# A change to a kernel

A Trainium2 kernel in raw Bass. Each change is traced through the code before it is run; then its result is given, and at the end why.

## The inputs

From the reference program:

~~~python
kernel_name = 'mk_gnn_preln_d1_gnn_r32_9343e1'
~~~

The reference program's inputs, by name, type and shape:

~~~text
x: float32 [3125, 128]
src: int32 [53125]
dst: int32 [53125]
L0_gnn_enc_W: float32 [3, 128, 128]
L0_gnn_enc_b: float32 [3, 128]
L0_gnn_conv_W: float32 [9, 128, 128]
L0_gnn_conv_att_src: float32 [9, 128]
L0_gnn_conv_att_dst: float32 [9, 128]
L0_gnn_conv_b: float32 [9, 128]
L0_gnn_dec_W: float32 [3, 128, 128]
L0_gnn_dec_b: float32 [3, 128]
~~~

## The kernel

This version passes the check below. Parts that the changes do not touch are left out, as marked.

~~~python
# ... lines 1 to 5 stand in the diff
U32 = mybir.dt.uint32
I16 = mybir.dt.int16
BF16 = mybir.dt.bfloat16
ALU = mybir.AluOpType
ACT = mybir.ActivationFunctionType
AX = mybir.AxisListType.X
NODES, FEAT, EDGES, LAYERS = 3125, 128, 53125, 9
SLOPE, LN_EPS, SOFTMAX_EPS = 0.2, 1e-5, 1e-16
LANES = 125
TILES = NODES // LANES
CHUNKS = 5
PER = TILES // CHUNKS
WIDE = PER * LANES
GRAIN = 25
ROWS = EDGES // GRAIN
ROWS_PER_LANE = ROWS // LANES
EDGES_PER_LANE = EDGES // LANES
# ... lines 23 to 26 left out
HALF = 80
WINDOW = 512
FETCHED = WINDOW - BLOCK
PASSES = WINDOW // 128
# ... lines 31 to 37 stand in the diff
    packed_d = nc.dram_tensor("packed_d", [EDGES + FETCHED], I32, kind="Internal").ap()
    firsts_d = nc.dram_tensor("firsts_d", [ROWS], F32, kind="Internal").ap()
    windows_d = nc.dram_tensor("windows_d", [ROWS, FETCHED], I32, kind="Internal").ap()
    counts_d = nc.dram_tensor("counts_d", [LANES, TILES, BLOCKS * BLOCK], F32, kind="Internal").ap()
    overlapping = bass.AP(tensor=packed_d.tensor, offset=0, ap=[[GRAIN, ROWS], [1, FETCHED]])
    top = ExitStack()
    with top:
        def sb(name, shape, dt=F32, stack=top):
            return stack.enter_context(nc.sbuf_tensor(name, shape, dt))
        def sem(name):
            return top.enter_context(nc.semaphore(name))
        ident = sb("ident", [128, 128])
# ... lines 50 to 52 left out
        psum = top.enter_context(nc.psum_tensor("psum", [128, 8, 512], F32))
        resident = ExitStack()
        with resident:
            counts = sb("counts", [LANES, TILES, NODES], I16, resident)
            build_counts(nc, src, dst, conv_W, att_src, att_dst, packed_d, firsts_d, windows_d,
                         overlapping, counts, ident, att_cols, whole, whole_ready, psum, sem)
# ... lines 59 to 66 left out
def build_counts(nc, src, dst, conv_W, att_src, att_dst, packed_d, firsts_d, windows_d,
                 overlapping, counts, ident, att_cols, whole, whole_ready, psum, sem):
    scope = ExitStack()
    with scope:
        def sb(name, shape, dt=F32):
            return scope.enter_context(nc.sbuf_tensor(name, shape, dt))
# ... lines 73 to 79 left out
        base = sb("base", [HALF, 2])
# ... lines 81 to 107 left out
        step = sem("dve_step")
# ... lines 109 to 280 left out
def build_counts_of_any(nc, src, dst, counts_d, whole, whole_ready, psum, sem):
    scope = ExitStack()
    with scope:
        def sb(name, shape, dt=F32):
            return scope.enter_context(nc.sbuf_tensor("any_" + name, shape, dt))
        COLUMNS = EDGES_PER_LANE + TILES
# ... lines 287 to 300 left out
        step = sem("dve_step")
# ... lines 302 to 376 left out
        def _(act):
            def one_block(b):
# ... lines 379 to 381 left out
                nc.scalar.activation(block_counts[:, :, :].rearrange("p t i -> p i t"),
                                     psum[0:LANES, 4, 0:CODES].rearrange("p (i t) -> p i t", t=TILES),
                                     ACT.Copy, scale=2.0, bias=-1.0).then_inc(block_copied, 1)
# ... lines 385 to 388 left out
def network(nc, x, enc_W, enc_b, conv_W, conv_b, dec_W, dec_b, out, counts, counts_d, ident, att_cols,
            whole, whole_ready, psum, sem):
    scope = ExitStack()
    with scope:
        streamed = counts is None
        when = 0 if streamed else 1
        def sb(name, shape, dt=F32):
            return scope.enter_context(nc.sbuf_tensor("any_" + name if streamed else name, shape, dt))
        hidden = sb("hidden", [128, 2, TILES, FEAT + 1])
        al = sb("al", [LANES, 2, TILES, 2])
        al_tiny = sb("al_tiny", [LANES, 2, TILES])
        al_minus = sb("al_minus", [LANES, 2, TILES])
# ... lines 401 to 407 stand in the diff
        peak = sb("peak", [LANES, PER])
        z_col = sb("z_col", [LANES, PER])
        row_cols = sb("row_cols", [LANES, 2, PER])
        denom = sb("denom", [LANES, PER])
        conv_bias = sb("conv_bias", [128, LAYERS])
# ... lines 413 to 421 left out
        x_chunk = spare[0:LANES, 384:384 + PER * FEAT]
        result = spare[0:LANES, 1024:1024 + PER * FEAT]
        dec_row = spare[0:1, 1664:1664 + FEAT]
        one_row = spare[0:1, 1800:1800 + LANES]
        if streamed:
            max_tile = sb("max_tile", [LANES, WIDE])
            weigh_tile = sb("weigh_tile", [LANES, WIDE])
            max_tile_in = sem("max_tile_in")
            weigh_tile_in = sem("weigh_tile_in")
# ... lines 431 to 434 left out
        x_again = sem("x_again")
        stored = sem("stored")
        ones_set = sem("ones_set")
# ... lines 438 to 440 left out
        nodes_ready = sem("nodes_ready")
# ... lines 442 to 444 left out
        dense_copied = sem("dense_copied")
        hidden_mm = sem("hidden_mm")
# ... lines 447 to 453 stand in the diff
        cols_ready = sem("cols_ready")
        rows_spread = sem("rows_spread")
        rows_ready = sem("rows_ready")
        distance_ready = sem("distance_ready")
# ... lines 458 to 460 left out
        weight_ready = sem("weight_ready")
        tile_used = sem("tile_used")
        denom_step = sem("denom_step")
        denom_ready = sem("denom_ready")
# ... lines 465 to 485 stand in the diff
            with taken(sp, whole, whole_ready, when):
                for c in range(CHUNKS):
                    sp.dma_start(x_all[:, PER * c:PER * (c + 1), :],
                                 x[node_rows(c), :].rearrange("(t p) f -> p t f", p=LANES)).then_inc(x_in[c], 16)
                sp.dma_start(enc_w, enc_W.rearrange("k i n -> i k n")).then_inc(consts_in, 16)
# ... lines 491 to 552 stand in the diff
            with taken(dve, whole, whole_ready, when):
                ln = [0]
                def link(ins):
# ... lines 556 to 562 stand in the diff
                    link(last)
                    for i in range(PER):
                        last = nc.vector.bn_aggr(moments[:, i, :], stats[:, i, :])
                    link(last)
# ... lines 567 to 575 left out
                    for i in range(PER):
                        last = nc.vector.tensor_scalar(node_major[:, i, :], x_all[:, PER * c + i, :], moments[:, i, 0:1],
# ... lines 578 to 608 stand in the diff
                    nc.vector.tensor_scalar(row_cols[:, 0, :], peak[:, :], HUGE, None, ALU.mult).then_inc(col_step, 1)
                    dve.wait_ge(col_step, 5 * g + 3)
                    nc.vector.tensor_tensor(z_col[:, :], row_cols[:, 0, :], al_d, ALU.add).then_inc(col_step, 1)
                    dve.wait_ge(col_step, 5 * g + 4)
                    nc.vector.tensor_scalar(z_col[:, :], z_col[:, :], 0.0, (1 - SLOPE) / SLOPE, ALU.max, ALU.mult).then_inc(col_step, 1)
                    dve.wait_ge(col_step, 5 * g + 5)
                    nc.vector.tensor_tensor(z_col[:, :], z_col[:, :], row_cols[:, 0, :], ALU.add).then_inc(col_done, 1)
# ... lines 616 to 630 stand in the diff
                        dve.wait_ge(weigh_tile_in, 16 * (TILES * g + t) + 16)
# ... lines 632 to 644 stand in the diff
                    nc.vector.reciprocal(denom[:, :], denom[:, :]).then_inc(denom_ready, 1)
                def add_x(c):
# ... lines 647 to 692 stand in the diff
                def dense(w, copied):
                    copied()
                    nc.tensor.matmul(psum[:, FINISH, 0:4 * LANES], w, feat_major[:, 0:4 * LANES], start=True, stop=True)
                    nc.tensor.matmul(psum[:, FINISH + 1, 0:LANES], w, feat_major[:, 4 * LANES:WIDE], start=True, stop=True).then_inc(dense_ready, 1)
                def make_hidden(f, k, first, frees_ring=False):
                    if first:
                        pe.wait_ge(weights_in, 32 * k + 32)
                    for i in range(PER):
                        at = (FEAT + 2) * (i % 3)
                        last = nc.tensor.matmul(psum[0:LANES, FINISH + i // 3, at:at + FEAT + 2], feat_major[:, LANES * i:LANES * (i + 1)],
                                                weights[:, :], start=True, stop=True)
                        if i == 0 and frees_ring:
                            last.then_inc(tile_used, TILES // CHUNKS)
                    last.then_inc(hidden_mm, 1)
                pe.wait_ge(consts_in, 64)
                for c in range(CHUNKS):
                    turn_nodes(c)
                    dense(enc_w[:, 0, :], lambda: pe.wait_ge(feats_ready, c + 1))
                    dense(enc_w[:, 1, :], lambda: pe.wait_ge(dense_copied, 3 * c + 1))
                    dense(enc_w[:, 2, :], lambda: pe.wait_ge(dense_copied, 3 * c + 2))
# ... lines 713 to 726 stand in the diff
                                                   ident[0:LANES, 0:LANES])
# ... lines 728 to 752 stand in the diff
                    yield first
                    yield lambda: dense(dec_w[:, 1, :], lambda: pe.wait_ge(dense_copied, 3 * CHUNKS + 2 * c + 1))
                    def logits():
                        pe.wait_ge(dense_copied, 3 * CHUNKS + 2 * c + 2)
                        pe.wait_ge(ones_set, 3)
                        for i in range(PER):
                            at = psum[0:LANES, FINISH + i // 4, FEAT * (i % 4):FEAT * (i % 4 + 1)]
                            nc.tensor.matmul(at, feat_major[:, LANES * i:LANES * (i + 1)], dec_w[:, 2, :], start=i % 4 == 0, stop=False,
                                             skip_group_check=True)
# ... lines 762 to 797 stand in the diff
                def copy_feats(f, bias):
                    act.wait_ge(nodes_turned, f + 1)
                    nc.scalar.activation(feat_major[:, 0:4 * LANES], psum[:, FINISH, 0:4 * LANES], ACT.Relu, bias=bias)
                    nc.scalar.activation(feat_major[:, 4 * LANES:WIDE], psum[:, FINISH + 1, 0:LANES], ACT.Relu, bias=bias).then_inc(feats_ready, 1)
                def copy_dense(number, func, bias):
# ... lines 803 to 812 stand in the diff
                        nc.scalar.activation(al_k[:, tiles, :], fresh(i, FEAT, FEAT + 2), ACT.Copy).then_inc(al_ready, 1)
                    for i, n in ((0, 3), (1, 2)):
                        tiles = slice(PER * c + 3 * i, PER * c + 3 * i + n)
                        last = nc.scalar.activation(hidden_k[:, tiles, 0:FEAT], fresh(i, 0, FEAT), ACT.Copy)
                    last.then_inc(hidden_ready, 1)
                    act.wait_ge(al_ready, 2 * f + 2)
                    own = slice(PER * c, PER * (c + 1))
                    nc.scalar.mul(tiny_k[:, own], al_k[:, own, 0], TINY)
                    nc.scalar.mul(minus_k[:, own], al_k[:, own, 0], -1.0)
                    nc.scalar.mul(fifth_k[:, own], al_k[:, own, 0], SLOPE).then_inc(al_scaled, 1)
                act.wait_ge(consts_in, 64)
                for c in range(CHUNKS):
                    act.wait_ge(variance_ready, c + 1)
                    nc.scalar.activation(spread[:, 1, :], spread[:, 0, :], ACT.Sqrt).then_inc(root_ready, 1)
# ... lines 827 to 868 stand in the diff
                        act.wait_ge(hidden_mm, LAYERS * CHUNKS + c + 1)
                        act.wait_ge(dec_in, 32)
                        if c:
                            act.wait_ge(stored, 16 * c)
# ... lines 873 to 918 stand in the diff
    return slice(WIDE * c, WIDE * (c + 1))
_INS = ["x", "src", "dst", "L0_gnn_enc_W", "L0_gnn_enc_b", "L0_gnn_conv_W", "L0_gnn_conv_att_src",
        "L0_gnn_conv_att_dst", "L0_gnn_conv_b", "L0_gnn_dec_W", "L0_gnn_dec_b"]
def kernel(**inputs):
    import numpy as _np
# ... lines 924 to 928 left out
    for name in _INS:
        a = _np.ascontiguousarray(inputs[name])
        arrays[f"in_{name}"] = a
        args.append(nc.dram_tensor(f"in_{name}", a.shape, _mybir.dt.from_np(a.dtype), kind="ExternalInput").ap())
    args.append(nc.dram_tensor("out_0", (NODES, FEAT), F32, kind="ExternalOutput").ap())
# ... lines 934 to 937 left out
~~~

## The check

Each version is built for the chip and then run in the instruction-level simulator with its race detector on. The run must end, and the outputs must be finite and agree with the reference within bounds. A version can fail by a data race, a semaphore race, a deadlock, NaN or inf, wrong values, a read of memory that it has not written, or a refusal by the build. The simulator fills memory that was never written with NaN and refuses most reads of bytes that still belong to an earlier tile. The race detector takes semaphore waits and drains, with what follows from them, as order. Queue order serves between TensorE's matmuls and transposes, except in the row-tile case below; on another engine it does not order a compute instruction's write after an earlier compute instruction's read, whatever the distance. It also counts as data races, when nothing orders them, two engines on one PSUM bank and 32-partition quadrant, reads included; two matmuls from different row tiles of one tiling mode into one bank and quadrant; and two Pool instructions in which different Q7 cores both read or both write the same 16 partitions, the cores being counted from each operand's start partition. A wait on an engine's compute instruction covers its earlier compute instructions. Most reads of SBUF or PSUM bytes last written under another tensor's name are refused, padding included.

## Change 1, to the kernel above

~~~diff
--- before.py
+++ after.py
@@ -1,5 +1,6 @@
 import concourse.bass as bass
 from concourse import mybir
+from collections import namedtuple
 from contextlib import ExitStack
 F32 = mybir.dt.float32
 I32 = mybir.dt.int32
@@ -31,7 +32,9 @@
 CODES = BLOCK * TILES
 SHIFT = 12
 NOWHERE = (1 << SHIFT) - 1
-RING = 4
+RING = 5
+LEAD = 3
+SLOTS = TILES * CHUNKS
 TINY = 2.0 ** -64
 HUGE = 2.0 ** 64
 def gat_program(nc, x, src, dst, enc_W, enc_b, conv_W, att_src, att_dst, conv_b, dec_W, dec_b, out):
@@ -401,7 +404,7 @@
         al_fifth = sb("al_fifth", [LANES, 2, TILES])
         ring = sb("ring", [128, RING, WIDE])
         rows = sb("rows", [LANES, 2, 2 * WIDE])
-        largest = sb("largest", [LANES, WIDE])
+        largest = sb("largest", [LANES, 2, WIDE])
         node_major = sb("node_major", [LANES, PER, FEAT])
         feat_major = sb("feat_major", [128, WIDE])
         weights = sb("layer_weights", [128, FEAT + 2])
@@ -447,7 +450,7 @@
         hidden_ready = sem("hidden_ready")
         al_ready = sem("al_ready")
         al_scaled = sem("al_scaled")
-        maxed = sem("maxed")
+        maxed = [sem("maxed_even"), sem("maxed_odd")]
         largest_turned = sem("largest_turned")
         col_step = sem("col_step")
         col_done = sem("col_done")
@@ -465,21 +468,38 @@
         sigmoid_ready = sem("sigmoid_ready")
         result_ready = sem("result_ready")
         block = scope.enter_context(nc.Block())
-        SUMS, FINISH, START = 0, 2, 4
+        SUMS, FINISH, START = 0, 4, 5
         PER_BANK = 512 // LANES
         def piece(bank, i, n=LANES):
             return psum[0:n, bank + i // PER_BANK, LANES * (i % PER_BANK):LANES * (i % PER_BANK) + LANES]
-        def sums(i, a=0, b=FEAT + 1):
+        def sums(even_odd, i, a=0, b=FEAT + 1):
             at = (FEAT + 1) * (i % 3)
-            return psum[0:LANES, SUMS + i // 3, at + a:at + b]
+            return psum[0:LANES, SUMS + 2 * even_odd + i // 3, at + a:at + b]
         def fresh(i, a, b):
             n = 3 - i
             return psum[0:LANES, FINISH + i, 0:n * (FEAT + 2)].rearrange("p (t f) -> p t f", f=FEAT + 2)[:, :, a:b]
-        def when_max_runs(own):
-            return [list(range(own * s // 20, own * (s + 1) // 20)) if s < 20 else [] for s in range(TILES)]
-        def max_plan(more, last_layer):
-            return when_max_runs(TILES if more else 20 if not last_layer else 0)
-        AFTER = 20
+        HELD_BACK = PER
+        EARLY = TILES - HELD_BACK
+        def maxima(ahead, c, first=0, end=TILES):
+            return [(ahead, c, t) for t in range(first, end)]
+        def in_slots(last_layer):
+            own = maxima(0, 1, EARLY) + maxima(0, 2) + maxima(0, 3) + maxima(0, 4)
+            done = TILES * (CHUNKS - 1) - 8
+            slots = [[] for _ in range(SLOTS)]
+            for k, m in enumerate(own):
+                slots[k * done // len(own)].append(m)
+            if not last_layer:
+                for k, m in enumerate(maxima(1, 0, 0, EARLY)):
+                    slots[done + k * (SLOTS - 1 - done) // EARLY].append(m)
+            return slots
+        AT_END = [maxima(1, 1, 0, 2), maxima(1, 1, 2, 11), maxima(1, 0, EARLY), maxima(1, 1, 11, 14), maxima(1, 1, 14, EARLY)]
+        BEFORE_LAYERS = [m for c in range(CHUNKS) for to in (0, 1) for m in maxima(0, to, PER * c, PER * c + PER) if (to, c) != (1, CHUNKS - 1)]
+        DENOMINATORS, DIVIDE, TURN_NODES, FINISH_EVERY, ADD_X = 0, 1, 3, 3, 15
+        TURN_MAX, COLUMNS, SPREAD, ROWS = 16, 17, 19, 20
+        def maxed_at(l, m):
+            ahead, c, t = m
+            k = following(l) if ahead else l
+            return maxed[parity(k, c)], TILES * alike_before(k, c) + t + 1
         node_rows = lambda c: slice(c * WIDE, (c + 1) * WIDE)
         @block.sync
         def _(sp):
@@ -491,62 +511,68 @@
                 sp.dma_start(enc_bias[:, :], enc_b.rearrange("k f -> f k"), allow_slow_non_contiguous=True).then_inc(consts_in, 16)
                 sp.dma_start(dec_bias[:, :], dec_b.rearrange("k f -> f k"), allow_slow_non_contiguous=True).then_inc(consts_in, 16)
                 sp.dma_start(conv_bias[:, :], conv_b.rearrange("k f -> f k"), allow_slow_non_contiguous=True).then_inc(consts_in, 16)
-                def load_tile(tile, loaded, used, l, c, t):
-                    n = TILES * (CHUNKS * l + c) + t
-                    if not (isinstance(n, int) and n == 0):
-                        sp.wait_ge(used, n)
+                def load_tile(tile, loaded, used, count, c, t):
+                    sp.wait_ge(used, count)
                     sp.dma_start(tile[:, :], counts_d[:, t, chunk_columns(c)]).then_inc(loaded, 16)
-                def load_max(l, c, t):
-                    load_tile(max_tile, max_tile_in, maxed, l, c, t)
-                def stream_step(l, c):
-                    more, last_layer = c < CHUNKS - 1, isinstance(l, int) and l == LAYERS - 1
-                    for t, maxima in enumerate(max_plan(more, last_layer)):
-                        load_tile(weigh_tile, weigh_tile_in, weight_ready, l, c, t)
-                        for a in maxima:
-                            load_max(*((l, c + 1) if more else (l + 1, 0)), a)
-                    if not more and not last_layer:
-                        for a in range(20, TILES):
-                            load_max(l + 1, 0, a)
+                def load_maxima(l, these, before):
+                    for m in these:
+                        used, count = maxed_at(l, before) if before else (ones_set, 1)
+                        load_tile(max_tile, max_tile_in, used, count, m[1], m[2])
+                        before = m
+                    return before
+                def stream_layer(l):
+                    last_layer = isinstance(l.number, int)
+                    before = (0, 1, EARLY - 1)
+                    for slot, these in enumerate(in_slots(last_layer)):
+                        load_tile(weigh_tile, weigh_tile_in, tile_used, TILES + SLOTS * l.number + slot, *divmod(slot, TILES))
+                        before = load_maxima(l, these, before)
+                        if last_layer and slot % TILES == TILES - 1:
+                            c = slot // TILES
+                            if c:
+                                store_result(c - 1)
+                            load_x(c)
+                    if not last_layer:
+                        load_maxima(l, sum(AT_END, []), before)
                 def load_weights(k):
                     at = slice(k, k + 1) if isinstance(k, int) else bass.ds(k, 1)
                     sp.dma_start(weights[:, 0:FEAT], conv_W[at, :, :].rearrange("l k n -> (l k) n")).then_inc(weights_in, 16)
                     sp.dma_start(weights[:, FEAT:FEAT + 2], att_cols[:, at, :].rearrange("p l a -> p (l a)")).then_inc(weights_in, 16)
+                def load_x(c):
+                    sp.dma_start(x_chunk.rearrange("p (t f) -> p t f", f=FEAT),
+                                 x[node_rows(c), :].rearrange("(t p) f -> p t f", p=LANES)).then_inc(x_again, 16)
+                def store_result(c):
+                    sp.wait_ge(result_ready, c + 1)
+                    sp.dma_start(out[node_rows(c), :].rearrange("(t p) f -> p t f", p=LANES),
+                                 result.rearrange("p (t f) -> p t f", f=FEAT)).then_inc(stored, 16)
                 load_weights(0)
                 if streamed:
-                    for t in range(TILES):
-                        load_max(0, 0, t)
-                def layer(l):
-                    sp.wait_ge(hidden_mm, CHUNKS * l + CHUNKS)
-                    load_weights(l + 1)
-                    if streamed:
-                        for c in range(CHUNKS):
-                            stream_step(l, c)
-                layer(0)
-                with sp.Fori(1, LAYERS - 1) as l:
-                    layer(l)
-                sp.wait_ge(tile_used, TILES * CHUNKS * (LAYERS - 1) + TILES)
+                    load_maxima(FIRST, BEFORE_LAYERS, None)
+                with sp.Fori(0, LAYERS // 2) as pair:
+                    for second in range(2):
+                        l = Layer(2 * pair + second, second, pair)
+                        sp.wait_ge(hidden_mm, CHUNKS * l.number + CHUNKS)
+                        load_weights(l.number + 1)
+                        if streamed:
+                            stream_layer(l)
+                sp.wait_ge(tile_used, SLOTS * (LAYERS - 1) + TILES)
                 sp.wait_ge(hidden_ready, CHUNKS * LAYERS)
                 sp.dma_start(dec_w, dec_W.rearrange("k i n -> i k n")).then_inc(dec_in, 16)
                 sp.dma_start(dec_row, dec_b[2:3, :]).then_inc(dec_in, 16)
-                for c in range(CHUNKS):
-                    if streamed:
-                        stream_step(LAYERS - 1, c)
-                    if c:
-                        sp.wait_ge(result_ready, c)
-                        sp.dma_start(out[node_rows(c - 1), :].rearrange("(t p) f -> p t f", p=LANES),
-                                     result.rearrange("p (t f) -> p t f", f=FEAT)).then_inc(stored, 16)
-                    sp.dma_start(x_chunk.rearrange("p (t f) -> p t f", f=FEAT),
-                                 x[node_rows(c), :].rearrange("(t p) f -> p t f", p=LANES)).then_inc(x_again, 16)
-                sp.wait_ge(result_ready, CHUNKS)
-                sp.dma_start(out[node_rows(CHUNKS - 1), :].rearrange("(t p) f -> p t f", p=LANES),
-                             result.rearrange("p (t f) -> p t f", f=FEAT)).then_inc(stored, 16)
+                if streamed:
+                    stream_layer(LAST)
+                else:
+                    load_x(0)
+                    for c in range(1, CHUNKS):
+                        store_result(c - 1)
+                        load_x(c)
+                store_result(CHUNKS - 1)
                 sp.wait_ge(stored, 16 * CHUNKS)
         @block.gpsimd
         def _(pool):
             with taken(pool, whole, whole_ready, when):
                 nc.gpsimd.memset(hidden[:, 0, :, FEAT:FEAT + 1], 1.0).then_inc(ones_set, 1)
                 nc.gpsimd.memset(hidden[:, 1, :, FEAT:FEAT + 1], 1.0).then_inc(ones_set, 1)
-                pool.wait_ge(tile_used, TILES * CHUNKS * (LAYERS - 1) + TILES)
+                pool.wait_ge(tile_used, SLOTS * (LAYERS - 1) + TILES)
                 nc.gpsimd.memset(one_row, 1.0).then_inc(ones_set, 1)
         @block.vector
         def _(dve):
@@ -556,7 +582,7 @@
                     ln[0] += 1
                     ins.then_inc(ln_step, 1)
                     dve.wait_ge(ln_step, ln[0])
-                for c in range(CHUNKS):
+                def normalise(c):
                     dve.wait_ge(x_in[c], 16)
                     for i in range(PER):
                         last = nc.vector.bn_stats(stats[:, i, :], x_all[:, PER * c + i, :])
@@ -578,31 +604,37 @@
                                                        spread[:, 1, i:i + 1], ALU.subtract, ALU.mult)
                     last.then_inc(nodes_ready, 1)
                     dve.wait_ge(nodes_ready, c + 1)
-                def take_max(l, c, t):
-                    g, par = l * CHUNKS + c, l % 2
-                    if t == 0 and not (isinstance(g, int) and g == 0):
-                        dve.wait_ge(largest_turned, g)
+                maxima_taken = [0]
+                def take_max(l, m, layers_before=None):
+                    ahead, c, t = m
+                    k = following(l) if ahead else l
+                    first_of_all = layers_before is None
+                    if t == 0 and not first_of_all:
+                        dve.wait_ge(largest_turned, step_number(k, c) - 1)
                     if t % PER == 0:
-                        dve.wait_ge(al_scaled, CHUNKS * l + t // PER + 1)
+                        dve.wait_ge(al_scaled, CHUNKS * k.number + t // PER + 1)
                     if streamed:
-                        dve.wait_ge(max_tile_in, 16 * (TILES * g + t) + 16)
+                        number = maxima_taken[0] if first_of_all else len(BEFORE_LAYERS) + SLOTS * l.number + maxima_taken[0]
+                        dve.wait_ge(max_tile_in, 16 * number + 16)
+                    maxima_taken[0] += 1
                     code = max_tile[:, :] if streamed else counts[:, t, chunk_columns(c)]
+                    own, al_s = largest[:, parity(k, c), :], al_tiny[:, k.second, t:t + 1]
+                    done, count = maxed_at(l, m)
                     if t == 0:
-                        ins = nc.vector.tensor_scalar(largest[:, :], code, tile_column(al_tiny, par, t), None, ALU.min)
+                        ins = nc.vector.tensor_scalar(own, code, al_s, None, ALU.min)
                     else:
-                        dve.wait_ge(maxed, TILES * g + t)
-                        ins = nc.vector.scalar_tensor_tensor(out=largest[:, :], in0=code, scalar=tile_column(al_tiny, par, t),
-                                                             in1=largest[:, :], op0=ALU.min, op1=ALU.max)
-                    ins.then_inc(maxed, 1)
+                        dve.wait_ge(done, count - 1)
+                        ins = nc.vector.scalar_tensor_tensor(out=own, in0=code, scalar=al_s, in1=own, op0=ALU.min, op1=ALU.max)
+                    ins.then_inc(done, 1)
                 def columns(l, c):
-                    g, par = l * CHUNKS + c, l % 2
+                    g = step_number(l, c)
                     first = isinstance(g, int) and g == 0
                     dve.wait_ge(largest_turned, g + 1)
                     nc.vector.tensor_reduce(out=peak[:, 0:4], in_=psum[0:LANES, START, 0:4 * LANES].rearrange("p (i s) -> p i s", s=LANES),
                                             axis=AX, op=ALU.max).then_inc(col_step, 1)
                     nc.vector.tensor_reduce(out=peak[:, 4:5], in_=psum[0:LANES, START + 1, 0:LANES],
                                             axis=AX, op=ALU.max).then_inc(col_step, 1)
-                    al_d = one_of(al, par)[:, tile_range(c), 1]
+                    al_d = al[:, l.second, tile_range(c), 1]
                     if not first:
                         dve.wait_ge(rows_spread, 3 * g)
                     dve.wait_ge(col_step, 5 * g + 2)
@@ -616,15 +648,15 @@
                     dve.wait_ge(col_done, g + 1)
                     nc.vector.tensor_scalar(row_cols[:, 1, :], z_col[:, :], SLOPE, None, ALU.mult).then_inc(cols_ready, 1)
                 def exponent(l, c, t):
-                    g, par = l * CHUNKS + c, l % 2
+                    g = step_number(l, c)
                     if t == 0:
                         dve.wait_ge(rows_ready, g + 1)
                     dve.wait_ge(distance_ready, TILES * g + t + 1)
                     slot = ring[0:LANES, t % RING, :]
-                    nc.vector.scalar_tensor_tensor(out=slot, in0=one_of(rows, g % 2)[:, WIDE:2 * WIDE], scalar=tile_column(al_fifth, par, t),
+                    nc.vector.scalar_tensor_tensor(out=slot, in0=rows[:, parity(l, c), WIDE:2 * WIDE], scalar=al_fifth[:, l.second, t:t + 1],
                                                    in1=slot, op0=ALU.subtract, op1=ALU.min).then_inc(exponent_ready, 1)
                 def weigh(l, c, t):
-                    g = l * CHUNKS + c
+                    g = step_number(l, c)
                     dve.wait_ge(exp_ready, TILES * g + t + 1)
                     slot = ring[0:LANES, t % RING, :]
                     if streamed:
@@ -632,13 +664,14 @@
                     code = weigh_tile[:, :] if streamed else counts[:, t, chunk_columns(c)]
                     nc.vector.scalar_tensor_tensor(out=slot, in0=code, scalar=1.0, in1=slot,
                                                    op0=ALU.add, op1=ALU.mult).then_inc(weight_ready, 1)
-                def denominators(g):
+                def denominators(l, c):
+                    g = step_number(l, c)
                     dve.wait_ge(tile_used, TILES * g + 2 * TILES)
                     dve.wait_ge(nodes_ready, g + CHUNKS)
                     for b, n in ((0, 3), (1, 2)):
                         last = nc.vector.tensor_scalar(
                             denom[:, 3 * b:3 * b + n],
-                            psum[0:LANES, SUMS + b, 0:n * (FEAT + 1)].rearrange("p (i f) -> p i f", f=FEAT + 1)[:, :, FEAT],
+                            psum[0:LANES, SUMS + 2 * parity(l, c) + b, 0:n * (FEAT + 1)].rearrange("p (i f) -> p i f", f=FEAT + 1)[:, :, FEAT],
                             2 * SOFTMAX_EPS, None, ALU.add)
                     last.then_inc(denom_step, 1)
                     dve.wait_ge(denom_step, g + 1)
@@ -647,46 +680,54 @@
                     dve.wait_ge(sigmoid_ready, c + 1)
                     dve.wait_ge(x_again, 16 * c + 16)
                     nc.vector.tensor_tensor(result, result, x_chunk, ALU.add).then_inc(result_ready, 1)
-                def step(l, c):
-                    g = l * CHUNKS + c
-                    last_layer = isinstance(l, int)
-                    more = c < CHUNKS - 1
-                    plan = max_plan(more, last_layer)
-                    exponent(l, c, 0)
-                    exponent(l, c, 1)
-                    if c:
-                        denominators(g - 1)
-                    for t in range(TILES):
-                        if t == AFTER + 1 and more:
+                def layer(l):
+                    last_layer = isinstance(l.number, int)
+                    maxima_taken[0] = 0
+                    exponent(l, 0, 0)
+                    exponent(l, 0, 1)
+                    for slot, these in enumerate(in_slots(last_layer)):
+                        c, t = divmod(slot, TILES)
+                        if slot + 2 < SLOTS:
+                            exponent(l, *divmod(slot + 2, TILES))
+                        weigh(l, c, t)
+                        for m in these:
+                            take_max(l, m, True)
+                        if c and t == DENOMINATORS:
+                            denominators(l, c - 1)
+                        if c < CHUNKS - 1 and t == COLUMNS:
                             columns(l, c + 1)
-                        if t + 2 < TILES:
-                            exponent(l, c, t + 2)
-                        weigh(l, c, t)
-                        for a in plan[t]:
-                            take_max(*((l, c + 1) if more else (l + 1, 0)), a)
-                        if last_layer and c and t == 10:
+                        if last_layer and c and t == ADD_X:
                             add_x(c - 1)
-                    if not more:
-                        denominators(g)
-                        if last_layer:
-                            add_x(c)
-                        else:
-                            for a in range(20, TILES):
-                                take_max(l + 1, 0, a)
-                            columns(l + 1, 0)
-                for t in range(TILES):
-                    take_max(0, 0, t)
-                columns(0, 0)
-                with dve.Fori(0, LAYERS - 1) as l:
-                    for c in range(CHUNKS):
-                        step(l, c)
+                    if last_layer:
+                        denominators(l, CHUNKS - 1)
+                        add_x(CHUNKS - 1)
+                        return
+                    for n, these in enumerate(AT_END):
+                        for m in these:
+                            take_max(l, m, True)
+                        if n == 0:
+                            denominators(l, CHUNKS - 1)
+                        if n == 3:
+                            columns(following(l), 0)
+                normalise(0)
                 for c in range(CHUNKS):
-                    step(LAYERS - 1, c)
+                    if c + 1 < CHUNKS:
+                        normalise(c + 1)
+                    for m in BEFORE_LAYERS:
+                        if m[2] // PER == c:
+                            take_max(FIRST, m)
+                columns(FIRST, 0)
+                with dve.Fori(0, LAYERS // 2) as pair:
+                    for second in range(2):
+                        layer(Layer(2 * pair + second, second, pair))
+                layer(LAST)
         @block.tensor
         def _(pe):
             with taken(pe, whole, whole_ready, when):
-                def turn_nodes(f):
+                def turn_nodes(f, rows_read=None):
                     pe.wait_ge(nodes_ready, f + 1)
+                    if rows_read is not None:
+                        pe.wait_ge(rows_ready, rows_read)
                     for i in range(PER):
                         last = nc.tensor.transpose(piece(FINISH, i, 128), node_major[:, i, :], ident[0:LANES, 0:LANES])
                     last.then_inc(nodes_turned, 1)
@@ -713,14 +754,22 @@
                     pe.wait_ge(dense_copied, 3 * c + 3)
                     make_hidden(c, 0, c == 0, frees_ring=True)
                     pe.wait_ge(hidden_ready, c + 1)
-                def turn_largest(g):
-                    pe.wait_ge(maxed, TILES * g + TILES)
+                def turn_largest(l, c):
+                    g = step_number(l, c)
+                    pe.wait_ge(*maxed_at(l, (0, c, TILES - 1)))
                     if not (isinstance(g, int) and g == 0):
                         pe.wait_ge(rows_ready, g)
+                    if isinstance(l.number, int) and l.number == LAYERS - 1:
+                        if c > 1:
+                            pe.wait_ge(sigmoid_ready, c - 1)
+                        pe.wait_ge(hidden_ready, CHUNKS * LAYERS)
+                    else:
+                        pe.wait_ge(hidden_ready, CHUNKS * (l.number + 1) + max(c - 1, 0))
                     for i in range(PER):
-                        last = nc.tensor.transpose(piece(START, i), largest[:, LANES * i:LANES * (i + 1)], ident[0:LANES, 0:LANES])
+                        last = nc.tensor.transpose(piece(START, i), largest[:, parity(l, c), LANES * i:LANES * (i + 1)], ident[0:LANES, 0:LANES])
                     last.then_inc(largest_turned, 1)
-                def spread_rows(g):
+                def spread_rows(l, c):
+                    g = step_number(l, c)
                     pe.wait_ge(cols_ready, g + 1)
                     for q in range(2 * PER):
                         last = nc.tensor.transpose(piece(START, q), row_cols[:, q // PER, q % PER:q % PER + 1].broadcast_to([LANES, LANES]),
@@ -728,25 +777,27 @@
                         if q % PER_BANK == PER_BANK - 1 or q == 2 * PER - 1:
                             last.then_inc(rows_spread, 1)
                 def add_tile(l, c, t):
-                    g = l * CHUNKS + c
+                    g = step_number(l, c)
                     pe.wait_ge(weight_ready, TILES * g + t + 1)
                     if t == 0:
-                        pe.wait_ge(nodes_ready, g + CHUNKS)
+                        pe.wait_ge(nodes_ready, g + CHUNKS - 1)
                     for i in range(PER):
-                        last = nc.tensor.matmul(sums(i), ring[0:LANES, t % RING, LANES * i:LANES * (i + 1)],
-                                                one_of(hidden[0:LANES], l % 2)[:, t, :], start=t == 0 and i % 3 == 0, stop=t == TILES - 1,
+                        last = nc.tensor.matmul(sums(parity(l, c), i), ring[0:LANES, t % RING, LANES * i:LANES * (i + 1)],
+                                                hidden[0:LANES, l.second, t, :], start=t == 0 and i % 3 == 0, stop=t == TILES - 1,
                                                 skip_group_check=True)
                     last.then_inc(tile_used, 1)
+                def rows_used(l, c):
+                    return step_number(l, min(c + 1, CHUNKS - 1)) + 1
                 def finish_next(l, c):
-                    f = (l + 1) * CHUNKS + c
-                    yield lambda: turn_nodes(f)
+                    f = step_number(following(l), c)
+                    yield lambda: turn_nodes(f, rows_used(l, c))
                     def hid():
                         pe.wait_ge(feats_ready, f + 1)
-                        make_hidden(f, l + 1, c == 0)
+                        make_hidden(f, l.number + 1, c == 0)
                     yield hid
                 def finish_decoder(c):
                     f = LAYERS * CHUNKS + c
-                    yield lambda: turn_nodes(f)
+                    yield lambda: turn_nodes(f, rows_used(LAST, c))
                     def first():
                         pe.wait_ge(dec_in, 32)
                         dense(dec_w[:, 0, :], lambda: pe.wait_ge(feats_ready, f + 1))
@@ -762,36 +813,32 @@
                             last = nc.tensor.matmul(at, one_row, dec_row, start=False, stop=True, skip_group_check=True)
                         last.then_inc(hidden_mm, 1)
                     yield logits
-                def step(l, c):
-                    g = l * CHUNKS + c
-                    last_layer = isinstance(l, int)
-                    more = c < CHUNKS - 1
+                def layer(l):
+                    last_layer = isinstance(l.number, int)
                     finish = lambda c: list(finish_decoder(c) if last_layer else finish_next(l, c))
-                    before = finish(c - 1) if c else []
-                    for t in range(TILES):
-                        if t % 2 == 0 and t // 2 < len(before):
-                            if t:
-                                pass
-                            before[t // 2]()
-                        if t == AFTER and more:
-                            turn_largest(g + 1)
-                        if t == AFTER + 2 and more:
-                            spread_rows(g + 1)
+                    for slot in range(SLOTS):
+                        c, t = divmod(slot, TILES)
+                        if t == 0:
+                            parts = finish(c - 1) if c else []
+                        if parts and t >= TURN_NODES and (t - TURN_NODES) % FINISH_EVERY == 0:
+                            parts.pop(0)()
+                        if c < CHUNKS - 1 and t == TURN_MAX:
+                            turn_largest(l, c + 1)
+                        if c < CHUNKS - 1 and t == SPREAD:
+                            spread_rows(l, c + 1)
                         add_tile(l, c, t)
-                    if not more:
-                        for part in finish(c):
-                            part()
-                        if not last_layer:
-                            turn_largest(g + 1)
-                            spread_rows(g + 1)
+                    for part in finish(CHUNKS - 1):
+                        part()
+                    if not last_layer:
+                        turn_largest(following(l), 0)
+                        spread_rows(following(l), 0)
                 pe.wait_ge(ones_set, 2)
-                turn_largest(0)
-                spread_rows(0)
-                with pe.Fori(0, LAYERS - 1) as l:
-                    for c in range(CHUNKS):
-                        step(l, c)
-                for c in range(CHUNKS):
-                    step(LAYERS - 1, c)
+                turn_largest(FIRST, 0)
+                spread_rows(FIRST, 0)
+                with pe.Fori(0, LAYERS // 2) as pair:
+                    for second in range(2):
+                        layer(Layer(2 * pair + second, second, pair))
+                layer(LAST)
         @block.scalar
         def _(act):
             with taken(act, whole, whole_ready, when):
@@ -803,10 +850,10 @@
                     act.wait_ge(dense_ready, number + 1)
                     nc.scalar.activation(feat_major[:, 0:4 * LANES], psum[:, FINISH, 0:4 * LANES], func, bias=bias)
                     nc.scalar.activation(feat_major[:, 4 * LANES:WIDE], psum[:, FINISH + 1, 0:LANES], func, bias=bias).then_inc(dense_copied, 1)
-                def copy_hidden(l, c, k):
-                    f = k * CHUNKS + c
-                    al_k, tiny_k, minus_k, fifth_k = (one_of(a, k % 2) for a in (al, al_tiny, al_minus, al_fifth))
-                    hidden_k = one_of(hidden[0:LANES], k % 2)
+                def copy_hidden(k, c):
+                    f = step_number(k, c)
+                    al_k, tiny_k, minus_k, fifth_k = (a[:, k.second] for a in (al, al_tiny, al_minus, al_fifth))
+                    hidden_k = hidden[0:LANES, k.second]
                     act.wait_ge(hidden_mm, f + 1)
                     for i, n in ((0, 3), (1, 2)):
                         tiles = slice(PER * c + 3 * i, PER * c + 3 * i + n)
@@ -827,42 +874,45 @@
                     copy_feats(c, 0.0)
                     for k, func in enumerate((ACT.Relu, ACT.Relu, ACT.Identity)):
                         copy_dense(3 * c + k, func, enc_bias[:, k:k + 1])
-                    copy_hidden(None, c, 0)
-                def copy_rows(g):
+                    copy_hidden(FIRST, c)
+                def copy_rows(l, c):
+                    g = step_number(l, c)
                     for b, n in enumerate((4, 4, 2)):
                         act.wait_ge(rows_spread, 3 * g + b + 1)
-                        last = nc.scalar.activation(one_of(rows, g % 2)[:, 4 * LANES * b:4 * LANES * b + LANES * n],
+                        last = nc.scalar.activation(rows[:, parity(l, c), 4 * LANES * b:4 * LANES * b + LANES * n],
                                                     psum[0:LANES, START + b, 0:LANES * n], ACT.Copy)
                     last.then_inc(rows_ready, 1)
                 def distance(l, c, t):
-                    g, par = l * CHUNKS + c, l % 2
-                    act.wait_ge(tile_used, TILES * g + TILES + (t - RING + 1 if t >= RING else [0, -3, -2, -1][t]))
-                    nc.scalar.activation(ring[0:LANES, t % RING, :], one_of(rows, g % 2)[:, 0:WIDE], ACT.Identity,
-                                         bias=tile_column(al_minus, par, t)).then_inc(distance_ready, 1)
+                    slot = TILES * c + t
+                    act.wait_ge(tile_used, TILES + SLOTS * l.number + max(slot - RING + 1, 0))
+                    if t == 0:
+                        act.wait_ge(rows_ready, step_number(l, c) + 1)
+                    nc.scalar.activation(ring[0:LANES, t % RING, :], rows[:, parity(l, c), 0:WIDE], ACT.Identity,
+                                         bias=al_minus[:, l.second, t:t + 1]).then_inc(distance_ready, 1)
                 def clamp(l, c, t):
-                    g = l * CHUNKS + c
+                    g = step_number(l, c)
                     act.wait_ge(exponent_ready, TILES * g + t + 1)
                     slot = ring[0:LANES, t % RING, :]
                     nc.scalar.activation(slot, slot, ACT.Relu).then_inc(clamped, 1)
                 def exp(l, c, t):
-                    g = l * CHUNKS + c
+                    g = step_number(l, c)
                     act.wait_ge(clamped, TILES * g + t + 1)
                     slot = ring[0:LANES, t % RING, :]
                     nc.scalar.activation(slot, slot, ACT.Exp, scale=-1.0).then_inc(exp_ready, 1)
-                def divide(g):
+                def divide(l, c):
+                    g = step_number(l, c)
                     act.wait_ge(denom_ready, g + 1)
                     act.wait_ge(nodes_turned, g + CHUNKS)
                     for i in range(PER):
-                        last = nc.scalar.activation(node_major[:, i, :], sums(i, 0, FEAT), ACT.Copy, scale=denom[:, i:i + 1])
+                        last = nc.scalar.activation(node_major[:, i, :], sums(parity(l, c), i, 0, FEAT), ACT.Copy, scale=denom[:, i:i + 1])
                     last.then_inc(nodes_ready, 1)
                 def finish_next(l, c):
-                    yield lambda: divide(l * CHUNKS + c)
-                    yield lambda: copy_feats((l + 1) * CHUNKS + c, conv_bias[:, bass.ds(l, 1)])
-                    yield lambda: copy_hidden(l, c, l + 1)
+                    yield lambda: divide(l, c)
+                    yield lambda: copy_feats(step_number(following(l), c), conv_bias[:, bass.ds(l.number, 1)])
+                    yield lambda: copy_hidden(following(l), c)
                 def finish_decoder(c):
-                    l = LAYERS - 1
-                    yield lambda: divide(l * CHUNKS + c)
-                    yield lambda: copy_feats((l + 1) * CHUNKS + c, conv_bias[:, l:l + 1])
+                    yield lambda: divide(LAST, c)
+                    yield lambda: copy_feats(LAYERS * CHUNKS + c, conv_bias[:, LAYERS - 1:LAYERS])
                     for k in range(2):
                         yield lambda k=k: copy_dense(3 * CHUNKS + 2 * c + k, ACT.Relu, dec_bias[:, k:k + 1])
                     def sigmoid():
@@ -873,46 +923,44 @@
                         nc.scalar.activation(result[:, 0:4 * FEAT], psum[0:LANES, FINISH, 0:4 * FEAT], ACT.Sigmoid)
                         nc.scalar.activation(result[:, 4 * FEAT:5 * FEAT], psum[0:LANES, FINISH + 1, 0:FEAT], ACT.Sigmoid).then_inc(sigmoid_ready, 1)
                     yield sigmoid
-                def step(l, c):
-                    g = l * CHUNKS + c
-                    last_layer = isinstance(l, int)
-                    more = c < CHUNKS - 1
+                def layer(l):
+                    last_layer = isinstance(l.number, int)
                     finish = lambda c: list(finish_decoder(c) if last_layer else finish_next(l, c))
-                    before = finish(c - 1) if c else []
-                    if not (isinstance(g, int) and g == 0):
-                        act.wait_ge(rows_ready, g + 1)
-                    for t in range(RING - 1):
-                        distance(l, c, t)
-                    clamp(l, c, 0)
-                    for t in range(TILES):
-                        if t + 1 < TILES:
-                            clamp(l, c, t + 1)
+                    for slot in range(LEAD):
+                        distance(l, *divmod(slot, TILES))
+                    clamp(l, 0, 0)
+                    for slot in range(SLOTS):
+                        c, t = divmod(slot, TILES)
+                        if slot + 1 < SLOTS:
+                            clamp(l, *divmod(slot + 1, TILES))
                         exp(l, c, t)
-                        if t + RING - 1 < TILES:
-                            distance(l, c, t + RING - 1)
-                        if t % 2 == 0 and t // 2 < len(before):
-                            before[t // 2]()
-                        if t == AFTER + 2 and more:
-                            copy_rows(g + 1)
-                    if not more:
-                        for part in finish(c):
-                            part()
-                        if not last_layer:
-                            copy_rows(g + 1)
-                copy_rows(0)
-                with act.Fori(0, LAYERS - 1) as l:
-                    for c in range(CHUNKS):
-                        step(l, c)
-                for c in range(CHUNKS):
-                    step(LAYERS - 1, c)
-def one_of(buffers, n):
-    if isinstance(n, int):
-        return buffers[:, n]
-    own = buffers[:, bass.ds(n, 1)]
-    rest = " ".join("abcd"[:len(own.shape) - 2])
-    return own.rearrange(f"p o {rest} -> p (o {rest[0]}) {rest[1:]}")
-def tile_column(columns, par, t):
-    return one_of(columns, par)[:, t:t + 1]
+                        if slot + LEAD < SLOTS:
+                            distance(l, *divmod(slot + LEAD, TILES))
+                        if t == 0:
+                            parts = finish(c - 1) if c else []
+                        if parts and t >= DIVIDE and (t - DIVIDE) % FINISH_EVERY == 0:
+                            parts.pop(0)()
+                        if c < CHUNKS - 1 and t == ROWS:
+                            copy_rows(l, c + 1)
+                    for part in finish(CHUNKS - 1):
+                        part()
+                    if not last_layer:
+                        copy_rows(following(l), 0)
+                copy_rows(FIRST, 0)
+                with act.Fori(0, LAYERS // 2) as pair:
+                    for second in range(2):
+                        layer(Layer(2 * pair + second, second, pair))
+                layer(LAST)
+Layer = namedtuple("Layer", "number second pair")
+FIRST, LAST = Layer(0, 0, 0), Layer(LAYERS - 1, 0, LAYERS // 2)
+def following(l):
+    return Layer(l.number + 1, 1 - l.second, l.pair + l.second)
+def step_number(l, c):
+    return CHUNKS * l.number + c
+def parity(l, c):
+    return (CHUNKS * l.second + c) % 2
+def alike_before(l, c):
+    return CHUNKS * l.pair + (CHUNKS * l.second + c) // 2
 def tile_range(c):
     return slice(PER * c, PER * (c + 1))
 def chunk_columns(c):
~~~

### Trace

1. Hunks in order.
- `RING` goes 4 to 5, with `LEAD = 3` and `SLOTS = 125`.
- `largest` becomes `[LANES, 2, WIDE]`.
- `maxed` becomes two semaphores.
- PSUM: `SUMS, FINISH, START = 0, 4, 5`, with `sums` taking two banks per parity.
- Maxima are planned by `in_slots`, `AT_END` and `BEFORE_LAYERS`.
- Sync: loads follow the new plan; `load_x` and `store_result` are factored out.
- Vector: `normalise` interleaves with maxima; `layer` replaces `step`.
- Tensor: `turn_nodes` and `turn_largest` gain waits.
- Scalar: distances run three slots ahead across chunks.
- `Layer` replaces dynamic parity indexing; loops run over pairs of layers.

2. PSUM map. Sums hold banks 0-1 and 2-3, FINISH 4-5, START 5-7. Bank 5 is now shared. Can a FINISH write meet a START read there? `turn_nodes(f, rows_used(l, c))` for chunk 0 waits `rows_ready` at 5l+2, so `copy_rows(l, 1)` has finished reading banks 5-7. The vector reads in `columns` come before `cols_ready`, hence before that. For chunk 4 the wait is 5l+5, the last rows of the layer. FINISH after START is closed.

3. Now START after FINISH. `turn_largest(l, c')` waits `hidden_ready` at 5(l+1)+max(c'-1,0). At c'=2 that is 5(l+1)+1, which `copy_hidden(following(l), 0)` supplies at scalar slot t=7. The tensor issue is at t=16. For `turn_largest(following(l), 0)` the value is 5(l+2), all five copies of the next layer. In the last layer it is `sigmoid_ready` at c'-1 plus `hidden_ready` 45 (5 encoder + 40). Both counts are reached.

4. Sums. Step g reuses the banks of g-2. `pe.wait_ge(nodes_ready, g + CHUNKS - 1)`: the encoder gives 5, and the divide of g-2 brings g+4. Equal, so the scalar reads are done, and through `denom_ready` the vector's as well. `parity` = (5*second+c)%2 equals g%2 because 10*pair is even. Two engines are on different banks meanwhile.

5. Ring. 25 % 5 = 0, so `t % RING` continues across chunks. Distance for slot 5 waits 25+125l+1, meaning tile 0 was used. Slot 124 waits for 120 uses, tile 119. Slots 0-4 of a layer wait for all earlier layers. The encoder supplies the initial 25 through `frees_ring` (5 per chunk). A deadlock? At slot 0 the scalar queue needs tile 0 only before distance 5, issued at slot 2; tile 0 needs exp 0, already issued. No cycle.

6. Rows. `copy_rows(l, c+1)` overwrites the buffer of step g-1. Its distance reads precede the vector exponents of g-1, whose `exponent_ready` the scalar queue has awaited in `clamp`. That is a semaphore order, so both old reads are covered. `distance` at t==0 waits `rows_ready`; the copy is at t=20 and that distance is issued at t=22.

7. Maxima plan. Own maxima: 5+75=80 over slots 0..90. Next layer: 20 over 92..122. `AT_END`: 2+9+5+3+6=25. Total 125, matching the `SLOTS * l.number` count. Chunk 1 ends at slot 4, before its `columns` at 17; chunk 2 ends at 33, before 42; chunk 3 at 62, before 67; chunk 4 at 90, before 92. Step (l,2) begins at slot 5 and waits `largest_turned` 5l+1, so (l,0) has left that half of `largest`. `alike_before` is 5*pair+(5*second+c)//2, which is g//2. The counts per semaphore are monotone.

8. Layer end. The group `maxima(1, 0, EARLY)` needs chunk 4 scaled, which needs the last divide; `denominators` runs at n==0, earlier. `columns` follows n==3, and the tensor queue turns after finish(4). No circular wait. In the prologue, `normalise(1)` needs the scalar queue to finish chunk 0, which needs no maximum.

9. Can the streamed loads race? `stream_layer` opens with `before = (0, 1, EARLY - 1)`. For layer 0 the last early maximum is (0,0,24), not (0,1,19): the list for c=4 holds only `to` = 0. So the first layer-0 load of `max_tile` waits `maxed_odd` 20, reached before (0,0,24) reads the tile. Neither `hidden_mm` 5 nor `tile_used` 25 orders it. This is a real race, but only when `counts is None`, inside `taken(..., when)` with `when` 0. The other network runs from resident counts. Lines deciding `whole` are left out; the streamed form belongs to `build_counts_of_any`, the general fallback.

10. Space with resident counts, in bytes:
- `counts` 156250, `ident` 512, `hidden` 25800, the al arrays 1000;
- `ring` 12500, `rows` 10000, `largest` 5000;
- `node_major` 2560, `feat_major` 2500, weights 520, small columns 136.

The sum is 216778, against 211778 before. The Trainium skill gives 224 KiB active (229376) and about 208 KiB (212992) after a 16 KiB descriptor scratch. The total passes the second figure by 3786 and lies 12598 under the first. Lines 924-928, where the scratch might be set, and 413-421 are left out, so the effective limit is not shown. This stays open as the main risk.

11. Remaining accesses. `al[:, l.second, ...]` views are static slices, legal for every engine. `bass.ds(l.number, 1)` keeps a one-element step. `x_chunk` is reloaded after `store_result(c-1)` waits `result_ready` c, so `add_x` has read it. The scalar `stored` wait at 16c is met by the same call.

12. Weighing. On the resident path every shared buffer and bank closes by a counted wait. The riskiest new access is bank 5, closed by `pe.wait_ge(rows_ready, rows_read)` and the `hidden_ready` wait in `turn_largest`. The streamed race needs the fallback branch to be taken. The space total could bring a refusal if the full scratch is reserved; that would be met first. The forecast is a pass, with a build refusal as the chief alternative.

Verdict before the run: it passes the check (chance of passing: 63 in 100).

### Result

The version was refused by the build.

~~~text
AssertionError: ran out of SBUF while allocating tensor node_major (dt.float32[125, 5, 128]); need 2560B, have 1496B (base=227848, top=229344)
  line 983, in kernel: gat_program(nc, *args)
  line 62, in gat_program: network(nc, x, enc_W, enc_b, conv_W, conv_b, dec_W, dec_b, out, counts, None, ident, att_cols,
  line 408, in network: node_major = sb("node_major", [LANES, PER, FEAT])
  line 399, in sb: return scope.enter_context(nc.sbuf_tensor("any_" + name if streamed else name, shape, dt))
~~~

## Trying a fix

Before `node_major`, which needs 2560 bytes, SBUF is filled to 227848 of 229344; 1496 remain. Line 62 is the resident call. The change set this off twice: `RING = 5` adds 2500 bytes and `largest` as `[LANES, 2, WIDE]` adds 2500. Without them 6496 remained, and `node_major`, `feat_major`, the weights and the small columns take 5716, so at most 780 were spare. Step 10 left this open. A repair has to recover about 5000 bytes. The second `largest` carries the new plan of maxima, so it stays; `feat_major` is written only once `node_major` has been turned, so both can share one tensor. The fifth ring slot goes; as 25 % 4 is 1, its index must then count across chunks. Step 9's streamed race gets its missing wait too.

~~~diff
--- before.py
+++ after.py
@@ -33,5 +33,5 @@
 SHIFT = 12
 NOWHERE = (1 << SHIFT) - 1
-RING = 5
+RING = 4
 LEAD = 3
 SLOTS = TILES * CHUNKS
@@ -406,6 +406,6 @@
         rows = sb("rows", [LANES, 2, 2 * WIDE])
         largest = sb("largest", [LANES, 2, WIDE])
-        node_major = sb("node_major", [LANES, PER, FEAT])
-        feat_major = sb("feat_major", [128, WIDE])
+        feat_major = sb("feat_major", [128, PER * FEAT])
+        node_major = feat_major[0:LANES, :].rearrange("p (t f) -> p t f", f=FEAT)
         weights = sb("layer_weights", [128, FEAT + 2])
         peak = sb("peak", [LANES, PER])
@@ -548,4 +548,5 @@
                 if streamed:
                     load_maxima(FIRST, BEFORE_LAYERS, None)
+                    sp.wait_ge(*maxed_at(FIRST, (0, 0, TILES - 1)))
                 with sp.Fori(0, LAYERS // 2) as pair:
                     for second in range(2):
@@ -600,4 +601,6 @@
                     if c:
                         dve.wait_ge(nodes_turned, c)
+                    if c:
+                        dve.wait_ge(hidden_mm, c)
                     for i in range(PER):
                         last = nc.vector.tensor_scalar(node_major[:, i, :], x_all[:, PER * c + i, :], moments[:, i, 0:1],
@@ -653,5 +656,5 @@
                         dve.wait_ge(rows_ready, g + 1)
                     dve.wait_ge(distance_ready, TILES * g + t + 1)
-                    slot = ring[0:LANES, t % RING, :]
+                    slot = ring[0:LANES, (TILES * c + t) % RING, :]
                     nc.vector.scalar_tensor_tensor(out=slot, in0=rows[:, parity(l, c), WIDE:2 * WIDE], scalar=al_fifth[:, l.second, t:t + 1],
                                                    in1=slot, op0=ALU.subtract, op1=ALU.min).then_inc(exponent_ready, 1)
@@ -659,5 +662,5 @@
                     g = step_number(l, c)
                     dve.wait_ge(exp_ready, TILES * g + t + 1)
-                    slot = ring[0:LANES, t % RING, :]
+                    slot = ring[0:LANES, (TILES * c + t) % RING, :]
                     if streamed:
                         dve.wait_ge(weigh_tile_in, 16 * (TILES * g + t) + 16)
@@ -783,5 +786,5 @@
                         pe.wait_ge(nodes_ready, g + CHUNKS - 1)
                     for i in range(PER):
-                        last = nc.tensor.matmul(sums(parity(l, c), i), ring[0:LANES, t % RING, LANES * i:LANES * (i + 1)],
+                        last = nc.tensor.matmul(sums(parity(l, c), i), ring[0:LANES, (TILES * c + t) % RING, LANES * i:LANES * (i + 1)],
                                                 hidden[0:LANES, l.second, t, :], start=t == 0 and i % 3 == 0, stop=t == TILES - 1,
                                                 skip_group_check=True)
@@ -888,15 +891,15 @@
                     if t == 0:
                         act.wait_ge(rows_ready, step_number(l, c) + 1)
-                    nc.scalar.activation(ring[0:LANES, t % RING, :], rows[:, parity(l, c), 0:WIDE], ACT.Identity,
+                    nc.scalar.activation(ring[0:LANES, slot % RING, :], rows[:, parity(l, c), 0:WIDE], ACT.Identity,
                                          bias=al_minus[:, l.second, t:t + 1]).then_inc(distance_ready, 1)
                 def clamp(l, c, t):
                     g = step_number(l, c)
                     act.wait_ge(exponent_ready, TILES * g + t + 1)
-                    slot = ring[0:LANES, t % RING, :]
+                    slot = ring[0:LANES, (TILES * c + t) % RING, :]
                     nc.scalar.activation(slot, slot, ACT.Relu).then_inc(clamped, 1)
                 def exp(l, c, t):
                     g = step_number(l, c)
                     act.wait_ge(clamped, TILES * g + t + 1)
-                    slot = ring[0:LANES, t % RING, :]
+                    slot = ring[0:LANES, (TILES * c + t) % RING, :]
                     nc.scalar.activation(slot, slot, ACT.Exp, scale=-1.0).then_inc(exp_ready, 1)
                 def divide(l, c):
~~~

The space returns to the total of the passing version: 2500 bytes from the ring, 2500 from the shared tensor. Writes of `feat_major` wait `nodes_turned`; the next `divide` follows a wait on `hidden_mm`, and `normalise` now waits it too. Distance `slot` waits the use of tile `slot - 4`, and a layer's first distances wait all earlier tiles. The main risk is a left-out view over `largest` or the ring, used by the now interleaved `normalise`, which the refusal hid. Chance of passing: 77 in 100.

The patched version passed the check.

The run confirms the layout, the four-slot index and the shared tensor together; none was run alone, and the patched version was not run on a chip. The patch cures the fault. It gives up the fifth ring slot and any write of `node_major` while `feat_major` is still read. The forecast's view over `largest` or the ring was a guess at left-out lines. No result shown tests the added streamed wait.

## Why change 1 failed

The rule is the allocator's: all SBUF buffers live at once must fit one partition, used or idle, and `counts` alone holds 156250 B of it. Before the change a ring of four and a single `largest` kept the total within the limit. No semaphore wait bears on this: a smaller buffer, or two buffers that share bytes because their uses never overlap, makes room.

On a chip. The build refuses this version, so no program exists and nothing reaches a chip.

The trace in hindsight. Step 10 went wrong. Its own sums were right, 211778 B before and 216778 after. It wrote that the total "passes the second figure by 3786", then called the limit "not shown", and step 12 forecast a pass. The printed figures were enough for a refusal: the Trainium skill gives about 208 KiB usable, so the passing kernel's listed buffers left at most about 1,200 B for 5000 B of growth.

The message fits that figure: the buffers listed through `largest` sum to 211062, and adding 16384 gives 227446, 402 below the reported base. That the scratch lies below them is likely, not stated.

Step 9's streamed race stands on the printed lines: `before = (0, 1, EARLY - 1)` names a maximum taken before (0, 0, 24) in the first layer. The patched version adds a wait for that last maximum before the layers begin, which closes it on the printed lines.

The other counts rechecked, those of steps 5 and 7, hold for the version with five ring slots.

To carry over. When a change deepens or doubles SBUF buffers beside a large resident one, add the listed bytes before and after against the 208 KiB that the Trainium skill calls usable. If the listed buffers alone exceed it, forecast a refusal even though some allocations are not printed.
